# A change to a kernel

A Trainium2 kernel in raw Bass. Each change is traced through the code before it is run; then its result is given, and at the end why.

## The inputs

From the reference program:

~~~python
kernel_name = 'mk_conv_seq_d2_conv_nhwc768_r4_295d19'
~~~

The reference program's inputs, by name, type and shape:

~~~text
x: float32 [1, 48, 48, 192]
L0_conv_qkv_w: float32 [192, 576]
L0_conv_qkv_b: float32 [576]
L0_conv_proj_w: float32 [192, 192]
L0_conv_proj_b: float32 [192]
L0_conv_rel_pos_h: float32 [95, 16]
L0_conv_rel_pos_w: float32 [95, 16]
L0_conv_ln1_g: float32 [192]
L0_conv_ln1_b: float32 [192]
L0_conv_ln2_g: float32 [192]
L0_conv_ln2_b: float32 [192]
L0_conv_mlp_w1: float32 [192, 768]
L0_conv_mlp_b1: float32 [768]
L0_conv_mlp_w2: float32 [768, 192]
L0_conv_mlp_b2: float32 [192]
L1_conv_g1: float32 [192]
L1_conv_be1: float32 [192]
L1_conv_g2: float32 [192]
L1_conv_be2: float32 [192]
L1_conv_w1: float32 [8, 24, 24, 2]
L1_conv_b1: float32 [8, 24, 2]
L1_conv_w2: float32 [8, 24, 24, 2]
L1_conv_b2: float32 [8, 24, 2]
L1_conv_fc1_w: float32 [192, 768]
L1_conv_fc1_b: float32 [768]
L1_conv_fc2_w: float32 [768, 192]
L1_conv_fc2_b: float32 [192]
~~~

## The kernel

This version passes the check below. Parts that the changes do not touch are left out, as marked.

~~~python
from contextlib import ExitStack
import concourse.bass as bass
from concourse import mybir
F32 = mybir.dt.float32
F16 = mybir.dt.float16
ALU = mybir.AluOpType
ACT = mybir.ActivationFunctionType
AX = mybir.AxisListType.X
ds = bass.ds
S = 48
N = S * S
C = 192
# ... lines 13 to 17 left out
NT = N // T
CT = 4
NC = NT // CT
CW = CT * T
HID = 4 * C
HM = HID // 128
KT = N // 128
QW = 2 * CW
NQ = N // QW
STEPS = NQ * KT
GS = STEPS // NQ
MP = 5
MW = 464
GT = KT // NQ
GU = GT * MP
LEAD = 15
H3 = 3
OR = 6
OT = S // OR
# ... lines 37 to 46 left out
WS = 256.0
# ... lines 48 to 53 left out
def norm_chunk(dve, nc, src, stats, mv, rstd, dst, sem, n, dst_free, beside_root=lambda: None):
# ... lines 55 to 68 left out
    for t in range(CT):
        ins = nc.vector.tensor_scalar(dst[:, t, :], src[:, t, :], mv[:, t, 0:1], rstd[:, 1, t:t + 1],
                                      ALU.subtract, ALU.mult)
# ... lines 72 to 75 left out
def build(nc, d, out):
    ctx = ExitStack()
    with ctx:
        def sb(name, shape, dt=F32, where=ctx):
            return where.enter_context(nc.sbuf_tensor(name, shape, dt))
        def sem(name):
            return ctx.enter_context(nc.semaphore(name))
        def norm_sems(name):
            return {k: sem(f"{name}_{k}") for k in ("stats", "mean", "var", "rstd", "out")}
        kq_d = nc.dram_tensor("kq_d", (2, 2, C, N), F16).ap()
        qw_d = nc.dram_tensor("qw_d", (2, C, N), F16).ap()
        rel_d = nc.dram_tensor("rel_d", (2, NH, S, 2, N), F16).ap()
        m_d = nc.dram_tensor("m_d", (2, QW), F16).ap()
        u1_d = nc.dram_tensor("u1_d", (S, 2, KF, C), F32).ap()
        x3_d = nc.dram_tensor("x3_d", (N, C), F32).ap()
# ... lines 91 to 100 left out
        w_up = [sb("w_up0", [C2, 2, 2, HID], F16)]
        w_dn = [sb("w_dn0", [128, 2, HM, C], F16)]
# ... lines 103 to 116 left out
        with ExitStack() as r:
            qc0, kc0 = (sb(n, [128, N], F16, r) for n in ("qc0", "kc0"))
# ... lines 119 to 135 left out
        with ExitStack() as r:
            stage = [[sb(f"stage_{part}{i}", [2 * S, H3, N], F16, r) for part in ("hi", "lo")] for i in range(2)]
# ... lines 138 to 141 left out
        ka = sb("ka", [128, 2, N], F16)
        qv = sb("qv", [128, 2, NV, QW], F16)
        qc1, kc1 = (sb(n, [128, N], F16) for n in ("qc1", "kc1"))
        qc, kc = (qc0, qc1), (kc0, kc1)
        spare = sb("spare", [128, 2 * N], F16)
        with ExitStack() as r:
            stage.append([sb(f"stage_{part}2", [2 * S, H3, N], F16, r) for part in ("hi", "lo")])
        with ExitStack() as r:
            q96 = [sb(f"q96_{k}", [2 * S, 2, H3, N], F16, r) for k in ("h", "w")]
            stat1 = sb("stat1", [2 * S, S, 2 * S], F16, r)
            stat = [sb("stat0", [2 * S, S, 2 * S], F16, r), stat1]
        with ExitStack() as r:
            sb("below_hi3", [128, 2 * H3 * N], F16, r)
            hi3 = sb("stage_hi3", [2 * S, H3, N], F16, r)
            sb("below_lo3", [128, H3 * N + 2 * S * S], F16, r)
            stage.append([hi3, sb("stage_lo3", [2 * S, H3, N], F16, r)])
        with ExitStack() as r:
            v_ext = sb("v_ext", [128, 2, KT, 32], F32, r)
            prob = sb("prob", [128, 4, QW], F32, r)
            o_sb = sb("o_sb", [128, 2, CW], F32, r)
            w_up_f = [sb(f"w_up_f{i}", [C2, 2, HID], F32, r) for i in range(2)]
            w_dn_f = [sb(f"w_dn_f{i}", [128, HM, C], F32, r) for i in range(2)]
        with ExitStack() as r:
            hid_f = sb("hid_f", [128, HM, CW], F32, r)
        f_x = sb("f_x", [C2, 2, KG, 2, S])
        f_a = sb("f_a", [C2, 2, KG, 2, S])
        f_r = sb("f_r", [C2, 2, KG, 2, S])
        f_y = sb("f_y", [2 * S, KG, C])
        f_c = sb("f_c", [2 * S, KG, C])
        f_o = sb("f_o", [2 * S, KG, C])
        f_u = sb("f_u", [2 * S, KG, C])
        h1 = sb("h1", [T, CT, C])
        hid = sb("hid", [128, HM, 2, CW], F16)
        u_sb = sb("u_sb", [4 * KF, CT, C])
        w_up.append(sb("w_up1", [C2, 2, 2, HID], F16))
        w_dn.append(sb("w_dn1", [128, 2, HM, C], F16))
        xnt_f = sb("xnt_f", [C2, 2, CW])
        y_sb = sb("y_sb", [T, CT, C])
        f_in = sb("f_in", [2 * S, 2, KG, C])
        at_t = sb("at_t", [C2 + 1, 2, CW])
        ps = ctx.enter_context(nc.psum_tensor("ps", [128, 8, 512], F32))
        first_in = sem("first_in")
        consts = sem("consts")
        sel_in = sem("sel_in")
        fw_zero = sem("fw_zero")
        fw_neg = sem("fw_neg")
        w_mlp_in = sem("w_mlp_in")
        w_scaled = sem("w_scaled")
        w_hi = sem("w_hi")
        w_pair = sem("w_pair")
        x_hi = sem("x_hi")
        x_lo = sem("x_lo")
        exponent = sem("exponent")
        ones_row = sem("ones_row")
        rel_in = [sem("rel_in0"), sem("rel_in1")]
        mask_in = sem("mask_in")
        halves = sem("halves")
        rel_h16 = sem("rel_h16")
        stat_done = sem("stat_done")
        x_in = [sem("x_in0"), sem("x_in1")]
        ln1 = norm_sems("ln1")
        t1_ps = sem("t1_ps")
        xnt_ok = sem("xnt_ok")
        kq_ps = sem("kq_ps")
        kq_hi = sem("kq_hi")
        kq_lo = sem("kq_lo")
        v_ps = sem("v_ps")
        v_ok = sem("v_ok")
        k_out = [sem("k_out0"), sem("k_out1")]
        q_rows_out = [sem("q_rows_out0"), sem("q_rows_out1")]
        qw_ok = sem("qw_ok")
        kqw_out = [sem("kqw_out0"), sem("kqw_out1")]
        qh_in = [sem(f"qh_in{i}") for i in range(NC // 2)]
        qw_in = sem("qw_in")
        op_ps = sem("op_ps")
        op_hi = sem("op_hi")
        op_lo = sem("op_lo")
# ... lines 219 to 224 stand in the diff
        k_in = [sem("k_in0"), sem("k_in1")]
        qv_in = [sem("qv_in0"), sem("qv_in1")]
        wk_ok = sem("wk_ok")
        rel_pair = sem("rel_pair")
        v_one = sem("v_one")
        at_one = sem("at_one")
        v_in = sem("v_in")
        unit_ps = sem("unit_ps")
        unit_ok = sem("unit_ok")
        mx_red = sem("mx_red")
        m_out = sem("m_out")
        s_ps = sem("s_ps")
        p_ok = sem("p_ok")
        pv_ps = sem("pv_ps")
        o_ok = sem("o_ok")
        den_ok = sem("den_ok")
        at_ps = sem("at_ps")
        att_ok = sem("att_ok")
        xr_in = sem("xr_in")
        pr_ps = sem("pr_ps")
        x1_ok = sem("x1_ok")
        x1b_ok = sem("x1b_ok")
        ln2 = norm_sems("ln2")
        t2_ps = sem("t2_ps")
        xn2_ok = sem("xn2_ok")
        up0 = {k: sem(f"mlp0_{k}") for k in ("up_ps", "act", "hi", "lo", "dn_ps", "sum")}
        up1 = {k: sem(f"mlp1_{k}") for k in ("up_ps", "act", "hi", "lo", "dn_ps", "sum")}
        ln3 = norm_sems("ln3")
        h1_mul = sem("h1_mul")
        h1_ok = sem("h1_ok")
        r3_ok = sem("r3_ok")
        fw_ps = sem("fw_ps")
        u_ok = sem("u_ok")
        u_out = sem("u_out")
        f_in_ok = [sem("f_in0"), sem("f_in1")]
        fh_ps = sem("fh_ps")
        fx_ok = sem("fx_ok")
        f1_ps = sem("f1_ps")
        fa_ok = sem("fa_ok")
        fr_ok = sem("fr_ok")
        f2_ps = sem("f2_ps")
        fy_ok = sem("fy_ok")
        fc_ok = sem("fc_ok")
        fo_ok = sem("fo_ok")
        fi_ps = sem("fi_ps")
        fu_ok = sem("fu_ok")
        fu_out = sem("fu_out")
        u2_in = sem("u2_in")
        iw_ps = sem("iw_ps")
        x3_ok = sem("x3_ok")
        x3b_ok = sem("x3b_ok")
        x3_out = sem("x3_out")
        x3t_in = [sem("x3t_in0"), sem("x3t_in1")]
        ln4 = norm_sems("ln4")
        t4_ps = sem("t4_ps")
        xn4_ok = sem("xn4_ok")
        y_out = sem("y_out")
        block = ctx.enter_context(nc.Block())
        x_t = d["x"].rearrange("(t p) c -> p t c", p=T)
        NCONST = [0]
        FIRST = 16 * 5
        def load(eng, dst, src):
            eng.dma_start(dst, src, allow_slow_non_contiguous=True).then_inc(consts, 16)
            NCONST[0] += 16
        def load_weights(eng):
            load(eng, w_proj[C2:C2 + 1, 1, :], d["L0_conv_proj_b"].rearrange("(o c) -> o c", o=1))
            load(eng, w_proj[0:C2, :, :], d["L0_conv_proj_w"].rearrange("(k p) n -> p k n", p=C2))
            for i, bu in enumerate(("L0_conv_mlp_b1", "L1_conv_fc1_b")):
                load(eng, b_up[i][:, :], d[bu].rearrange("(m p) -> p m", p=128))
            load(eng, gain[1][:, :], d["L0_conv_ln2_g"].rearrange("(k p) -> p k", p=C2))
            load(eng, shift[1][:, :], d["L0_conv_ln2_b"].rearrange("(k p) -> p k", p=C2))
            load(eng, gain[2][:, :], d["L1_conv_g2"].rearrange("(k p) -> p k", p=C2))
            load(eng, shift[2][:, :], d["L1_conv_be2"].rearrange("(k p) -> p k", p=C2))
            for i, nm in enumerate(("L0_conv_mlp_b2", "L1_conv_g1", "L1_conv_be1", "L1_conv_fc2_b")):
                load(eng, rows[:, i, :], d[nm].rearrange("(o c) -> o c", o=1).to_broadcast([128, C]))
        def load_transforms(eng):
            load(eng, dft_w[:, :], d["c_dft_w"])
            load(eng, idft_w[:, :], d["c_idft_w"])
            load(eng, dft_h[:, :, :], d["c_dft_h"])
            load(eng, f_b1[:, :, :].rearrange("p r k -> p (r k)"), d["f_b1"].rearrange("r (k p) -> p (r k)", p=C2))
            for r in range(2):
                load(eng, f_b2[r * S:(r + 1) * S, :], d["f_b2"][r:r + 1, :].to_broadcast([S, C]))
        def load_filters(eng, layer):
            eng.wait_ge(fw_zero, 1)
            for b in range(NB):
                p0 = (b % 4) * BS
                load(eng, f_w[p0:p0 + BS, layer, b // 4, :, p0:p0 + BS],
                     d["f_w"][layer, :, b].rearrange("r k o -> k r o"))
        def wait_consts(eng):
            eng.wait_ge(consts, ALL_CONSTS)
        ALL_CONSTS = 16 * (2 + 4 + 2 + 4 + 3 + 1 + 2 + 2 * NB)
# ... lines 316 to 321 stand in the diff
                k = x // 6 * 5 + x % 6 + LEAD
                if x % 6 < 5:
                    if not (last and k // GU >= NQ - 1):
                        at[x].append(("max", k // GU + 1, k % GU))
                elif k % GU == GROUP_K and not (last and k // GU >= NQ):
                    at[x].append(("mt", k // GU, 0))
            for q in range(NQ):
                if not (first and q == 0):
                    at[2 * q * GS + 11].append(("out", q - 1, 0))
            return at
        def chunk_of(x, c):
            return x[:, ds(c, 1), :, :, :].rearrange("p o k l t -> p (o k) l t")
        def is_at(n, head):
            return isinstance(n, int) and n == head
        def units_of(n):
            return units(is_at(n, 0), is_at(n, NH - 1))
        def flat(n):
            return [u for x in range(2 * STEPS) for u in units_of(n)[x]]
        before = [("max", 0, k) for k in range(GU)] + [("max", 1, k) for k in range(LEAD)]
        before.insert(GU + 1, ("mt", 0, 0))
        U_HEAD = len(flat(1))
        U_ALL = len(before) + len(flat(0)) + (NH - 2) * U_HEAD + len(flat(NH - 1)) + 1
        PAIRS = STEPS // 2
        def units_before(n):
            return len(before) + (0 if is_at(n, 0) else n * U_HEAD - 1)
        def units_to(n, kind, group):
            return units_before(n) + [u[:2] for u in flat(n)].index((kind, group)) + 1
        FREE_BANK = 2
        M_STEP = 13
        def ring_slot(n, p, u):
            if is_at(n, NH - 1) and flat(n)[u][:2] == ("out", 1):
                return FREE_BANK
            return (len(before) + (0 if is_at(n, 0) else p * U_HEAD - 1) + u) % RING
        def s4(p, s):
            return (p * STEPS + s) % 4
        RING = 3
        assert U_HEAD % RING == 0 and MW * (MP - 1) < N <= MW * MP <= 512 * MP
        POOL_TILES = 4
        AT_SLOT, PROJECT_SLOT, NORM_SLOT = 64, 72, 92
        OP_ORDER = [(s, i) for tiles in (range(5), range(5, OT)) for s in (0, 2) for i in tiles]
        OP_ORDER += [(s, i) for s in (1, 3) for i in range(OT)]
        STAGE_OF = (0, 2, 1, 3)
        def op_done(s, i):
            return OP_ORDER.index((s, i)) + 1
        def operand_tiles(s, i):
            b = 2 * (OP_ORDER.index((s, i)) % 4)
            if s % 2 == 0:
                o = [x[:, :, i * OR * S:(i + 1) * OR * S].rearrange("p n (b y) -> p b n y", b=2) for x in stage[STAGE_OF[s]]]
                return o, ps[0:2 * S, b:b + 2, 0:9 * S].rearrange("p b (n y) -> p b n y", n=H3)
            o = [x[:, :, :].rearrange("p n (h w) -> p (n h) w", w=S)[:, :, i * OR:(i + 1) * OR]
                 .rearrange("p x (b y) -> p x b y", b=2) for x in stage[STAGE_OF[s]]]
            return o, ps[0:2 * S, b:b + 2, 0:9 * S].rearrange("p b (y x) -> p x b y", y=3)
        @block.sync
        def _(sp):
            def load_x(c):
                wait_used(sp, ln1["out"], c - 1)
                sp.dma_start(xin2[c % 2][:, :, :], x_t[:, c * CT:(c + 1) * CT, :]).then_inc(x_in[c % 2], 16)
            def load_q96(k, c2):
                cols = slice(2 * c2 * CW, 2 * (c2 + 1) * CW)
                for r, part in enumerate((0, 1, 0)):
# ... lines 382 to 418 left out
                      .then_inc((k_out if i < 2 else q_rows_out)[c % 2], 16)
                if c in (2, 4):
                    load_q_rows(c // 2 - 1)
                sp.wait_ge(qw_ok, c * 2 + 2)
                for i in range(2):
                    dst = qw_d[:, i * C2:(i + 1) * C2, c * CW:(c + 1) * CW]
                    sp.dma_start(dst.rearrange("l p t -> p l t"), khlw[:, c % 2, i, :, :]).then_inc(kqw_out[c % 2], 16)
                if c in (2, 4):
                    load_q_columns(c // 2 - 1)
            load_q_rows(NC // 2 - 1)
            load_q_columns(NC // 2 - 1)
            sp.dma_start(sel[:, :, :], d["c_sel"]).then_inc(sel_in, 16)
            def load_c(n, p, step=None):
                parts = [(qc[p][0:HD, :], kq_d[1, 0:1, ds(n * HD, HD), :]),
                         (kc[p][0:HD, :], kq_d[0, 0:1, ds(n * HD, HD), :])]
                for ab in range(2):
                    parts.append((qc[p][HD + ab * S:HD + (ab + 1) * S, :], rel_d[ab, ds(n, 1), :, 0, :]))
                for i, (dst, src) in enumerate(parts):
                    if step is not None:
                        sp.wait_ge(s_ps, step + i)
                    sp.dma_start(dst, src.rearrange("o p t -> (o p) t")).then_inc(c_in[p], 16)
            def load_k(n, p, step=None):
                for r, part in enumerate((0, 0, 1)):
                    if step is not None:
                        sp.wait_ge(s_ps, step + r)
                    sp.dma_start(ka[r * HD:(r + 1) * HD, p, :],
                                 kq_d[0, part:part + 1, ds(n * HD, HD), :].rearrange("o p t -> (o p) t"))\
                      .then_inc(k_in[p], 16)
            def load_qv(n, q, b, step=None):
                def rows(ab, i):
                    return rel_d[ab, ds(n, 1), i * R3:(i + 1) * R3, :, q * QW:(q + 1) * QW]\
                        .rearrange("o r h t -> (r h) o t").to_broadcast([2 * R3, 3, QW])
                v3 = qv[:, b, :, :].rearrange("p (i j) t -> p i j t", j=3)
                parts = [(qv[r * HD:(r + 1) * HD, b, :, :],
                          kq_d[1, part:part + 1, ds(n * HD, HD), q * QW:(q + 1) * QW]
                          .rearrange("o p t -> p o t").to_broadcast([HD, NV, QW]))
                         for r, part in enumerate((0, 1, 0))]
                for i in range(3):
                    r = 3 * HD
                    parts.append((v3[r:r + 2 * R3, i, :, :], rows(0, i)))
                    r += 2 * R3
                    parts.append((v3[r:r + 2 * R3, :, i, :], rows(1, i)))
                for i, (dst, src) in enumerate(parts):
                    if step is not None:
                        wait_used(sp, s_ps, step + i)
                    sp.dma_start(dst, src).then_inc(qv_in[b], 16)
            def m_through_dram(n, p, q, count):
                b = (p + q) % 2
                sp.wait_ge(unit_ok, count)
                sp.dma_start(m_d[b].rearrange("(k t) -> k t", t=128), mneg[:, :]).then_inc(m_out, 16)
                sp.wait_ge(m_out, 16 * (n * NQ + q + 1))
                sp.dma_start(qv[QR:QR + 1, b, :, :],
                             m_d[b:b + 1, :].unsqueeze(1).to_broadcast([1, NV, QW])).then_inc(qv_in[b], 16)
            def period(n, p):
                last = is_at(n, NH - 1)
                for q in range(1, NQ):
                    step = n * STEPS + (q - 1) * GS
                    load_qv(n, q, (p + q) % 2, step)
                    m_through_dram(n, p, q, units_to(n, "mt", q))
                    if q == 1 and not last:
# ... lines 479 to 502 stand in the diff
                for k in range(2):
                    for h in range(2):
                        r = 3 * HD + 2 * R3 * k + h
                        sp.dma_start(ka[r:r + 2 * R3 - 1:2, p, :], d["c_onehot"][(2 * k + h) * R3:(2 * k + h + 1) * R3, :])\
                          .then_inc(onehot_k_in[p], 16)
                sp.dma_start(ka[QR:QR + 1, p, :], d["c_onehot"][4 * R3:4 * R3 + 1, :]).then_inc(onehot_k_in[p], 16)
            def load_first_c():
                for dst, src in ((qc, kq_d[1]), (kc, kq_d[0])):
                    sp.dma_start(dst[0][0:HD, :], src[0, 0:HD, :]).then_inc(c_in[0], 16)
            onehot_c(0)
            for c in range(2):
                sp.wait_ge(k_out[c], 32 * NC // 2)
            load_first_c()
            sp.wait_ge(op_lo, op_done(0, 3))
            store_rel(0, slice(0, N // 2))
            sp.wait_ge(op_lo, op_done(0, OT - 1))
            sp.dma_start(qc[0][HD:HD + S, :], stage[0][0][0:S, 0, :]).then_inc(c_in[0], 16)
            store_rel(0, slice(N // 2, N))
            sp.wait_ge(op_lo, op_done(1, OT - 1))
            sp.dma_start(qc[0][HD + S:HD + 2 * S, :], stage[2][0][0:S, 0, :]).then_inc(c_in[0], 16)
            store_rel(1, i0=0, i1=1, done=q_first)
            sp.wait_ge(q_out[0], ROW_STORES)
            sp.wait_ge(c_in[0], 64)
            load_k(0, 0)
            onehot_k(0)
# ... lines 528 to 542 stand in the diff
                sp.dma_start(w_up_f[i][:, :, :], d[up].rearrange("(k p) n -> p k n", p=C2)).then_inc(w_mlp_in, 16)
                sp.wait_ge(s_ps, step + 2)
                sp.dma_start(w_dn_f[i][:, :, :], d[dn].rearrange("(k p) n -> p k n", p=128)).then_inc(w_mlp_in, 16)
            def two_periods(i):
                period(2 * i, 0)
                period(2 * i + 1, 1)
            for i in range(NH // 2 - 1):
                two_periods(i)
            period(NH - 2, 0)
            period(NH - 1, 1)
            def load_xr(c):
                wait_used(sp, x1_ok, c)
                sp.dma_start(xin[:, :, :], x_t[:, ds(c * CT, CT), :]).then_inc(xr_in, 16)
            u1_t = u1_d.rearrange("(t a) r k c -> (a r k) t c", a=2)
            u2_t = u2_d.rearrange("(t a) r k c -> (a r k) t c", a=2)
            def store_u1(c):
                sp.wait_ge(u_ok, c + 1)
                sp.dma_start(u1_t[:, ds(c * CT, CT), :], u_sb[:, :, :]).then_inc(u_out, 16)
            def block0(c, more):
                if more:
                    load_xr(c + 1)
                if not is_at(c, 0):
                    store_u1(c - 1)
            load_xr(0)
            chunks(block0)
            store_u1(NC - 1)
            sp.wait_ge(u_out, 16 * NC)
            def f_load(g):
                for r in range(2):
                    sp.dma_start(f_in[r * S:(r + 1) * S, g % 2, :, :],
                                 u1_d[:, r, ds(g * KG, KG), :]).then_inc(f_in_ok[g % 2], 16)
            def f_store(g):
                sp.wait_ge(fu_ok, g + 1)
                for r in range(2):
                    sp.dma_start(u2_d[:, r, ds(g * KG, KG), :],
                                 f_u[r * S:(r + 1) * S, :, :]).then_inc(fu_out, 16)
            f_load(0)
            f_load(1)
            for g in range(G):
                if g + 2 < G:
                    sp.wait_ge(fh_ps, g + 1)
                    f_load(g + 2)
                f_store(g)
            sp.wait_ge(fu_out, 32 * G)
            def load_u2(c):
                wait_used(sp, iw_ps, c)
                sp.dma_start(u_sb[:, :, :], u2_t[:, ds(c * CT, CT), :]).then_inc(u2_in, 16)
            def store_out(c):
                sp.wait_ge(up1["sum"], c + 1)
                sp.dma_start(out[c * CW:(c + 1) * CW, :].rearrange("(j p) c -> p j c", p=128), y_o[:, :, :])\
                  .then_inc(y_out, 16)
            def to_wide_tiles(c):
                rows_c = x3_d[c * CW:(c + 1) * CW, :]
                sp.wait_ge(x3_ok, c + 1)
                sp.dma_start(rows_c.rearrange("(t p) c -> p t c", p=T), x1[:, ds(c * CT, CT), :]).then_inc(x3_out, 16)
                sp.wait_ge(x3_out, 16 * (c + 1))
                sp.dma_start(x3t[:, c % 2, :, :], rows_c.rearrange("(j p) c -> p j c", p=128))\
                  .then_inc(x3t_in[c % 2], 16)
            def block1(c, more):
                if more:
                    load_u2(c + 1)
                if not is_at(c, 0):
                    store_out(c - 1)
                if more:
                    to_wide_tiles(c + 1)
            load_u2(0)
            to_wide_tiles(0)
            chunks(block1)
            store_out(NC - 1)
            sp.wait_ge(y_out, 16 * NC)
        @block.gpsimd
        def _(pool):
            nc.gpsimd.memset(rstd[:, 2, :], -0.5).then_inc(exponent, 1)
            pool.wait_ge(exponent, 1)
            for i in range(2):
                nc.gpsimd.memset(xnk[i][C2:C2 + 1, :, :], 1.0)
                ins = nc.gpsimd.memset(xnt[i][C2:C2 + 1, :, :], 1.0)
            ins.then_inc(ones_row, 1)
            pool.wait_ge(ones_row, 1)
            nc.gpsimd.memset(f_w[:, :, :, :, :], 0.0).then_inc(fw_zero, 1)
            def columns_first(c):
                wait_used(pool, kqw_out[c % 2], 32 * (c // 2))
                for i in range(2):
                    pool.wait_ge(kq_lo, 4 * c + 3 + i)
                    nc.gpsimd.tensor_copy(khlw[:, c % 2, i, :, :].rearrange("p l (w h) -> p l w h", w=S),
                                          khl[:, c % 2, 2 + i, :, :].rearrange("p l (h w) -> p l w h", w=S))\
                      .then_inc(qw_ok, 1)
            norm_root(pool, nc, rstd, ln1, 0)
            norm_root(pool, nc, rstd, ln1, 1)
            pool.wait_ge(mask_in, 16)
            pool.wait_ge(ln1["rstd"], 2)
            nc.gpsimd.memset(mask[4 * HD:6 * HD, 2:3], -1.0).then_inc(halves, 1)
            pool.wait_ge(halves, 1)
            nc.gpsimd.tensor_copy(half_of[:, 1:2], mask[:, 0:1])
            nc.gpsimd.tensor_scalar(half_of[:, 0:1], mask[:, 0:1], -1.0, 1.0, ALU.mult, ALU.add).then_inc(halves, 1)
            for c in range(NC):
                if c + 2 < NC:
                    norm_root(pool, nc, rstd, ln1, c + 2)
                columns_first(c)
            pool.wait_ge(op_ps, 4 * OT)
            pool.wait_ge(q_first, 32)
            pool.wait_ge(q_rest, 32)
            nc.gpsimd.memset(v_ext[:, :, :, HD:HD + 1], 1.0)
            nc.gpsimd.memset(v_ext[:, :, :, HD + 1:32], 0.0).then_inc(v_one, 1)
            pool.wait_ge(v_one, 1)
            pool.wait_ge(v_ok, 3 * NC)
            def copy_v(n, p):
                nc.gpsimd.tensor_copy(v_ext[:, p, :, 0:HD],
# ... lines 651 to 676 stand in the diff
                    pool.wait_ge(sems["hi"], c * HM + m + 1)
                    nc.gpsimd.tensor_tensor(hid[:, m, 1, :], hid_f[:, m, :], hid[:, m, 0, :],
                                            ALU.subtract).then_inc(sems["lo"], 1)
            def bias_into(c, row, norm, done):
                pool.wait_ge(norm["out"], c + 1)
                x1_c = x1[:, ds(c * CT, CT), :]
                nc.gpsimd.tensor_tensor(x1_c, x1_c, rows[0:T, row:row + 1, :].to_broadcast([T, CT, C]),
                                        ALU.add).then_inc(done, 1)
            def block0(c, more):
                lo_of_hidden(c, up0, range(POOL_TILES))
                if more:
                    norm_root(pool, nc, rstd, ln2, c + 1)
                    bias_into(c + 1, 0, ln2, x1b_ok)
                if not is_at(c, 0):
                    skip(c - 1)
                norm_root(pool, nc, rstd, ln3, c)
            def skip(c):
                pool.wait_ge(h1_ok, c + 1)
                nc.gpsimd.tensor_tensor(r3[:, ds(c * CT, CT), :], h1[:, :, :], y_sb[:, :, :],
                                        ALU.add).then_inc(r3_ok, 1)
            norm_root(pool, nc, rstd, ln2, 0)
            bias_into(0, 0, ln2, x1b_ok)
            chunks(block0)
            skip(NC - 1)
            def bias_into_wide(c):
                pool.wait_ge(x3t_in[c % 2], 16 * (c // 2 + 1))
                x = x3t[:, c % 2, :, :]
                nc.gpsimd.tensor_tensor(x, x, rows[:, 3:4, :].to_broadcast([128, 3, C]), ALU.add).then_inc(x3b_ok, 1)
            def block1(c, more):
                if more:
                    norm_root(pool, nc, rstd, ln4, c + 1)
                pool.wait_ge(up1["lo"], (c + 1) * HM)
                bias_into_wide(c)
            norm_root(pool, nc, rstd, ln4, 0)
            chunks(block1)
        @block.scalar
        def _(act):
            act.wait_ge(exponent, 1)
            nc.scalar.activation(f_wn[:, 0, 0:CT], rstd[:, 2, :], ACT.Copy)
            act.wait_ge(first_in, FIRST)
            nc.scalar.activation(w_qkv[0:C2, :, C:2 * C], w_qkv[0:C2, :, C:2 * C], ACT.Copy, scale=SCALE)
            nc.scalar.activation(w_qkv[C2:C2 + 1, 1, C:2 * C], w_qkv[C2:C2 + 1, 1, C:2 * C], ACT.Copy,
                                 scale=SCALE).then_inc(wk_ok, 1)
            def in_key_order(x):
                return x.rearrange("p (j a b) -> p a j b", j=3, b=R3)
            def gain_bias(c):
                act.wait_ge(t1_ps, c + 1)
                wait_used(act, v_ps, c - 1)
                for k in range(2):
                    nc.scalar.activation(xnt[c % 2][0:C2, k, :], ps[0:C2, k, 0:CW], ACT.Identity,
                                         bias=shift[0][:, k:k + 1], scale=gain[0][:, k:k + 1])
                    nc.scalar.activation(in_key_order(xnk[c % 2][0:C2, k, :]),
                                         ps[0:C2, k, 0:CW].rearrange("p (a j b) -> p a j b", j=3, b=R3),
                                         ACT.Identity, bias=shift[0][:, k:k + 1],
                                         scale=gain[0][:, k:k + 1]).then_inc(xnt_ok, 1)
            gain_bias(0)
            def table_hi(i):
                act.wait_ge(rel_in[i], 16)
                nc.scalar.activation(rel_hi[i][:, :, :], rel[i][:, :, :], ACT.Copy).then_inc(rel_h16, 1)
            def table(i, e):
# ... lines 737 to 759 left out
            act.dma_start(m_d[0].rearrange("(k t) -> k t", t=128), mneg[:, :]).then_inc(m_out, 16)
            act.wait_ge(m_out, 16)
# ... lines 762 to 764 left out
            act.wait_ge(q_rest, 32)
# ... lines 766 to 769 left out
            def norm_transposed(c, i, ps_sem, done, bank=4):
                act.wait_ge(ps_sem, c + 1)
                wait_used(act, x_lo, c + i * NC)
                for k in range(2):
                    nc.scalar.activation(xnt_f[:, k, :], ps[0:C2, bank + k, 0:CW], ACT.Identity,
                                         bias=shift[1 + i][:, k:k + 1], scale=gain[1 + i][:, k:k + 1])\
                      .then_inc(done, 1)
                act.wait_ge(done, 2 * c + 2)
                nc.scalar.activation(chunk_of(xnt_all, c)[:, :, 0, :], xnt_f[:, :, :], ACT.Copy).then_inc(x_hi, 1)
            def period(n, p):
                for s in range(STEPS):
                    act.wait_ge(s_ps, n * STEPS + s + 1)
                    if not (is_at(n, 0) and s < 4):
# ... lines 783 to 786 left out
                    if s == 1 and not is_at(n, 0):
                        out_group(n - 1, 1 - p, NQ - 1)
                    elif s % GS == 1 and s > 1:
                        out_group(n, p, s // GS - 1)
                    if is_at(n, NH - 1):
# ... lines 792 to 795 left out
            def out_group(n, p, q):
                par = (NQ * p + q) % 2
# ... lines 798 to 800 left out
                elif q == 1 and not is_at(n, 0):
                    act.wait_ge(unit_ps, units_to(n, "out", -1))
                elif q == 0 and not is_at(n, 0):
# ... lines 804 to 814 left out
            out_group(NH - 1, 1, NQ - 1)
            def gelus(c, i, sems, between):
                wait_used(act, sems["lo"], c * HM)
                def hi(m):
                    act.wait_ge(sems["act"], c * HM + m + 1)
                    nc.scalar.activation(hid[:, m, 0, :], hid_f[:, m, :], ACT.Copy).then_inc(sems["hi"], 1)
                for m in range(HM):
# ... lines 822 to 824 left out
                    nc.scalar.activation(hid_f[:, m, :], ps[:, m % 2, 0:CW], ACT.Gelu,
                                         bias=b_up[i][:, m:m + 1], scale=1 / WS).then_inc(sems["act"], 1)
                    if m == 1:
                        wait_used(act, sems["dn_ps"], c)
                    if m > 0:
                        hi(m - 1)
                hi(HM - 1)
# ... lines 832 to 878 left out
        def _(pe):
# ... lines 880 to 924 left out
            def op_tile(s, i):
                g, tile = s // 2, OP_ORDER.index((s, i))
                if tile >= 4:
                    pe.wait_ge(op_lo, tile - 3)
                for j in range(OR):
                    r, bank = OR * i + j, ps[0:2 * S, 2 * (tile % 4) + j // 3, 0:9 * S]
                    if s % 2 == 0:
                        x = q96[0][:, g, :, r * S:(r + 1) * S]
                        o = bank.rearrange("p (n y) -> p n y", n=H3)[:, :, (j % 3) * S:(j % 3 + 1) * S]
# ... lines 934 to 944 left out
            pe.wait_ge(op_lo, 4 * OT)
            pe.wait_ge(onehot_c_in[0], 16)
            def ring_unit(n, p, unit, count, slot):
                kind, group, k = unit
                other = group // NQ % 2 if group > 0 else 0
                hp, q = (p + other) % 2, group % NQ
                if kind == "max" and is_at(n, 0) and group == NQ and k == 0:
# ... lines 952 to 954 left out
                if not (isinstance(count, int) and count < RING):
                    ends = is_at(n, NH - 1) and kind == "out" and group > 0
                    pe.wait_ge(unit_ok, count - (0 if ends else RING - 1))
                if kind == "max":
                    qt, w = q * GT + k // MP, k % MP * MW
                    end = min(w + MW, N)
                    mm_quarters(slot, end - w, qc[hp][0:HD + 2 * S, qt * 128:(qt + 1) * 128],
                                kc[hp][0:HD + 2 * S, w:end]).then_inc(unit_ps, 1)
                elif kind == "mt":
                    pe.wait_ge(mx_red, n * NQ + group + 1)
                    nc.tensor.matmul(ps[0:GT, slot, 0:128], mx[:, q * GT:(q + 1) * GT], ident[:, :],
                                     start=True, stop=True, tile_position=(0, 0)).then_inc(unit_ps, 1)
                else:
                    pe.wait_ge(o_ok, n * NQ + group + 1)
                    for t in range(CT):
                        for c in range(0, T, 32):
                            ins = nc.tensor.matmul(ps[c:c + 32, slot, t * 2 * (HD + 1):(t + 1) * 2 * (HD + 1)],
                                                   o_sb[:, (NQ * p + group) % 2, t * T + c:t * T + c + 32],
# ... lines 973 to 988 left out
            def norm_transposed(c, norm, done, bank=4):
                pe.wait_ge(norm["out"], c + 1)
                transposes(xh2[0], bank).then_inc(done, 1)
# ... lines 992 to 996 left out
            def scores(n, p, s, j):
                k0, q = (s % GS) * 128, s // GS
                if j == 0 and (s >= 2 or not is_at(n, 0)):
# ... lines 1000 to 1007 left out
            def values(n, p, s):
                q = s // GS
                pe.wait_ge(p_ok, n * STEPS + s + 2)
                if s % GS == 0 and not (is_at(n, 0) and q == 0):
                    pe.wait_ge(o_ok, n * NQ + q)
# ... lines 1013 to 1020 left out
            def period(n, p):
                at, u = units_of(n), 0
                if is_at(n, 1):
                    pe.wait_ge(onehot_k_in[1], 80)
                pe.wait_ge(k_in[p], 48 * ((n // 2) + 1))
                def slot_units(x):
                    nonlocal u
                    if is_at(n, NH - 1):
# ... lines 1029 to 1040 left out
                for s in range(0, STEPS, 2):
# ... lines 1042 to 1048 left out
                    if s == 0 and not is_at(n, 0):
                        values(n - 1, 1 - p, STEPS - 2)
                    if s == 0:
                        pe.wait_ge(v_in, n + 1)
# ... lines 1053 to 1064 left out
            def up(c, i, sems, before_tile):
                x = chunk_of(xnt_all, c)
                def hi_products(m):
                    wait_used(pe, sems["act"], c * HM + m - 1 if m > 1 or not is_at(c, 0) else 0)
                    for k in range(2):
                        for part in range(2):
                            mm(ps[:, m % 2, 0:CW], w_up[i][:, k, part, m * 128:(m + 1) * 128], x[:, k, 0, :],
                               start=(k == 0 and part == 0), stop=False)
                def lo_products(m):
                    for k in range(2):
                        ins = mm(ps[:, m % 2, 0:CW], w_up[i][:, k, 0, m * 128:(m + 1) * 128], x[:, k, 1, :],
# ... lines 1076 to 1088 left out
            def down(c, i, sems, half_way):
                W, late = (T, (1, 3)) if i == 0 else (128, (1,))
                def hi_products(t, tiles):
                    for m in tiles:
                        for part in range(2):
                            mm(down_tile(t), hid[:, m, 0, t * W:(t + 1) * W], w_dn[i][:, part, m, :],
                               start=(m == 0 and part == 0), stop=False)
                def lo_products(t):
                    for m in range(HM):
                        ins = mm(down_tile(t), hid[:, m, 1, t * W:(t + 1) * W], w_dn[i][:, 0, m, :],
# ... lines 1099 to 1103 left out
                for tiles in (range(HM - 2), range(HM - 2, HM - 1), range(HM - 1, HM)):
                    pe.wait_ge(sems["hi"], c * HM + tiles.stop)
# ... lines 1106 to 1109 left out
                pe.wait_ge(sems["lo"], (c + 1) * HM)
# ... lines 1111 to 1124 left out
            def block0(c, more):
                def project_next():
                    if is_at(c, 0):
                        ring_unit(NH - 1, 1, ("out", NQ - 1, 0), U_ALL - 1, FREE_BANK)
# ... lines 1129 to 1131 left out
                if is_at(c, 0):
# ... lines 1133 to 1140 left out
            pe.wait_ge(w_pair, 4)
# ... lines 1142 to 1214 left out
        def _(dve):
# ... lines 1216 to 1221 left out
            def table_parts(i):
                dve.wait_ge(rel_h16, i + 1)
                dve.wait_ge(halves, 1)
                nc.vector.scalar_tensor_tensor(out=rel_hi[i][:, :, :], in0=rel_hi[i][:, :, :],
                                               scalar=mask[:, 2:3], in1=rel[i][:, :, :],
                                               op0=ALU.mult, op1=ALU.add).then_inc(rel_pair, 1)
            for c in range(NC):
# ... lines 1229 to 1232 left out
                for i in range(4):
                    dve.wait_ge(kq_hi, 4 * c + i + 1)
                    lo, hi, x = khl[:, c % 2, i, 1, :], khl[:, c % 2, i, 0, :], ps[0:C2, 2 + i, 0:CW]
                    nc.vector.tensor_tensor(lo, x, hi, ALU.subtract).then_inc(kq_lo, 1)
# ... lines 1237 to 1242 left out
            for tile, (s, i) in enumerate(OP_ORDER):
                dve.wait_ge(op_hi, tile + 1)
                (out_hi, out_lo), x = operand_tiles(s, i)
                nc.vector.tensor_tensor(out_lo, x, out_hi, ALU.subtract).then_inc(op_lo, 1)
# ... lines 1247 to 1249 left out
            def lo_of_input(c, i):
                dve.wait_ge(x_hi, i * NC + c + 1)
                x = chunk_of(xnt_all, c)
                nc.vector.tensor_tensor(x[:, :, 1, :], xnt_f[:, :, :], x[:, :, 0, :], ALU.subtract).then_inc(x_lo, 1)
# ... lines 1254 to 1263 left out
            def ring_unit(n, p, unit, count, slot):
                kind, group, k = unit
                q = group % NQ
                dve.wait_ge(unit_ps, count + 1)
                if kind == "max":
                    if k == 0:
                        wait_used(dve, mx_red, 0 if is_at(n, 0) and group < NQ else n * NQ + group - 2)
                    nc.vector.tensor_reduce(mx_p[:, q * GT + k // MP, k % MP:k % MP + 1], ps[:, slot, 0:min(MW, N - k % MP * MW)], AX,
# ... lines 1272 to 1276 left out
                elif kind == "mt":
                    if not (is_at(n, 0) and group == 0):
                        dve.wait_ge(m_out, 16 * (n * NQ + group))
                    nc.vector.tensor_scalar(mneg[:, :], ps[0:GT, slot, 0:128], -1.0, None,
                                            ALU.mult).then_inc(unit_ok, 1)
                else:
# ... lines 1283 to 1287 left out
                    dve.wait_ge(den_ok, n * NQ + group + 1)
                    a = attn[:, 2 * CT * q:2 * CT * (q + 1), ds(head * HD, HD)]
                    nc.vector.tensor_tensor(a.rearrange("p (h t) c -> p h t c", h=2), o[:, :, :, 0:HD],
                                            r.unsqueeze(3).to_broadcast([T, 2, CT, HD]),
                                            ALU.mult).then_inc(unit_ok, 1)
            def period(n, p):
                for u, unit in enumerate(flat(n)):
                    if is_at(n, NH - 1) and unit[:2] == ("out", 1):
# ... lines 1296 to 1307 left out
            ring_unit(NH - 1, 1, ("out", NQ - 1, 0), U_ALL - 1, FREE_BANK)
            wait_consts(dve)
            def mlp_sum(c, sems, res_ok, free):
# ... lines 1311 to 1313 left out
                nc.vector.scalar_tensor_tensor(out=y_sb[:, :, :].rearrange("p (a b) c -> p a (b c)", a=2),
                                               in0=ps[0:T, 2:4, 0:2 * C], scalar=1 / WS,
                                               in1=x1[:, ds(c * CT, CT), :].rearrange("p (a b) c -> p a (b c)", a=2),
                                               op0=ALU.mult, op1=ALU.add).then_inc(sems["sum"], 1)
            def lo_of_hidden(c, sems, tiles):
                for m in tiles:
                    dve.wait_ge(sems["hi"], c * HM + m + 1)
                    nc.vector.tensor_tensor(hid[:, m, 1, :], hid_f[:, m, :], hid[:, m, 0, :],
                                            ALU.subtract).then_inc(sems["lo"], 1)
            def block0(c, more):
# ... lines 1324 to 1335 left out
                nc.vector.tensor_tensor(h1[:, :, :], xh2[1][:, :, :],
                                        rows[0:T, 1:2, :].to_broadcast([T, CT, C]), ALU.mult).then_inc(h1_mul, 1)
# ... lines 1338 to 1341 left out
            for g in range(G):
                dve.wait_ge(fa_ok, g + 1)
                wait_used(dve, f2_ps, g)
                nc.vector.tensor_scalar(f_r[:, :, :, 0, :], f_a[:, :, :, 1, :], -1.0, None, ALU.mult)
# ... lines 1346 to 1355 left out
                nc.vector.tensor_tensor(f_o[:, :, :], f_y[:, :, :], f_c[:, :, :], ALU.subtract).then_inc(fo_ok, 1)
# ... lines 1357 to 1366 left out
            def block1(c, more):
# ... lines 1368 to 1379 left out
                nc.vector.scalar_tensor_tensor(out=y[:, 0:2 * C], in0=ps[:, 2, 0:2 * C], scalar=1 / WS,
                                               in1=x3[:, 0:2 * C], op0=ALU.mult, op1=ALU.add)
                nc.vector.scalar_tensor_tensor(out=y[:, 2 * C:3 * C], in0=ps[:, 3, 0:C], scalar=1 / WS,
                                               in1=x3[:, 2 * C:3 * C], op0=ALU.mult, op1=ALU.add)\
# ... lines 1384 to 1392 left out
def constants():
# ... lines 1394 to 1405 left out
    rh, rw = rh.reshape(N), rw.reshape(N)
    x = np.arange(R3)[:, None]
    row, col = rh % R3 == x, rw % R3 == x
    c["c_onehot"] = np.concatenate([row, row, col, col, np.ones((1, N))]).astype(np.float16)
# ... lines 1410 to 1436 left out
def kernel(**inputs):
# ... lines 1438 to 1441 left out
    arrays = {"x": np.ascontiguousarray(inputs["x"]).reshape(N, C),
# ... lines 1443 to 1456 left out
    out = nc.dram_tensor("out_0", (N, C), F32, kind="ExternalOutput").ap()
# ... lines 1458 to 1460 left out
~~~

## The check

Each version is built for the chip and then run in the instruction-level simulator with its race detector on. The run must end, and the outputs must be finite and agree with the reference within bounds. A version can fail by a data race, a semaphore race, a deadlock, NaN or inf, wrong values, a read of memory that it has not written, or a refusal by the build. The simulator fills memory that was never written with NaN and refuses most reads of bytes that still belong to an earlier tile. The race detector takes semaphore waits and drains, with what follows from them, as order. Queue order serves between TensorE's matmuls and transposes, except in the row-tile case below; on another engine it does not order a compute instruction's write after an earlier compute instruction's read, whatever the distance. It also counts as data races, when nothing orders them, two engines on one PSUM bank and 32-partition quadrant, reads included; two matmuls from different row tiles of one tiling mode into one bank and quadrant; and two Pool instructions in which different Q7 cores both read or both write the same 16 partitions, the cores being counted from each operand's start partition. A wait on an engine's compute instruction covers its earlier compute instructions. Most reads of SBUF or PSUM bytes last written under another tensor's name are refused, padding included.

## Change 1, to the kernel above

~~~diff
--- before.py
+++ after.py
@@ -219,6 +219,7 @@
         q_out = [sem("q_out0"), sem("q_out1")]
         q_first = sem("q_first")
         q_rest = sem("q_rest")
+        q_cols = sem("q_cols")
         onehot_k_in = [sem("onehot_k_in0"), sem("onehot_k_in1")]
         onehot_c_in = [sem("onehot_c_in0"), sem("onehot_c_in1")]
         c_in = [sem("c_in0"), sem("c_in1")]
@@ -316,6 +317,7 @@
         assert GU * 6 == 2 * GS * 5
         GROUP_K = LEAD % 5 + 5
         ROW_STORES = 16 * 4
+        LATE_STORES = 16 * 2 * H3
         def units(first, last):
             at = {x: [] for x in range(2 * STEPS)}
             for x in range(2 * STEPS):
@@ -479,24 +481,34 @@
                         load_k(n + 1, 1 - p, step + M_STEP)
                     if q == 2 and not last and not is_at(n, NH - 2):
                         load_c(n + 2, p, step + M_STEP)
-                    if is_at(n, 0):
+                    if n < 2:
+                        store_late(n * NQ + q - 1)
+                    if is_at(n, 2):
                         load_mlp(q - 1, step + M_STEP + 3)
-                    if is_at(n, 1) and q == 1:
+                    if is_at(n, 3) and q == 1:
                         load_weights(sp)
-                    if is_at(n, 1) and q == 2:
+                    if is_at(n, 3) and q == 2:
                         load_transforms(sp)
-                    if is_at(n, 2):
+                    if is_at(n, 4):
                         load_filters(sp, q - 1)
                 if last:
                     return
                 load_qv(n + 1, 0, 1 - p, n * STEPS + (NQ - 1) * GS)
                 m_through_dram(n + 1, 1 - p, 0, units_to(n, "mt", NQ))
+                if n < 2:
+                    store_late(n * NQ + NQ - 1)
+                if is_at(n, 1):
+                    sp.wait_ge(q_cols, LATE_STORES)
+                    sp.wait_ge(q_out[1], LATE_STORES)
             def store_rel(s, cols=slice(0, N), i0=0, i1=H3, done=None):
                 first_head = 2 * H3 * (s // 2)
                 heads = rel_d[s % 2, first_head + 2 * i0:first_head + 2 * i1]
                 for hl in range(2):
                     sp.dma_start(heads[:, :, hl, cols].rearrange("(i e) r t -> (e r) i t", e=2),
                                  stage[STAGE_OF[s]][hl][:, i0:i1, cols]).then_inc(done or q_out[s // 2], 16)
+            def store_late(k):
+                s, done = ((3, q_cols), (2, q_out[1]))[k // H3]
+                store_rel(s, i0=k % H3, i1=k % H3 + 1, done=done)
             def onehot_c(p):
                 sp.dma_start(kc[p][HD:HD + 2 * S, :], d["c_onehot_c"]).then_inc(onehot_c_in[p], 16)
             def onehot_k(p):
@@ -528,15 +540,12 @@
             sp.wait_ge(q_first, 32)
             load_qv(0, 0, 0)
             store_rel(1, i0=1, done=q_rest)
-            store_rel(2, slice(0, N // 2))
-            store_rel(2, slice(N // 2, N))
+            sp.wait_ge(q_rest, 32)
             sp.wait_ge(op_lo, op_done(3, OT - 1))
-            store_rel(3)
-            onehot_k(1)
-            sp.wait_ge(q_rest, 32)
-            sp.wait_ge(q_out[1], ROW_STORES + 32)
+            sp.wait_ge(m_out, 16)
             onehot_c(1)
             load_c(1, 1)
+            onehot_k(1)
             def load_mlp(i, step):
                 up, dn = (("L0_conv_mlp_w1", "L0_conv_mlp_w2"), ("L1_conv_fc1_w", "L1_conv_fc2_w"))[i]
                 sp.wait_ge(s_ps, step)
@@ -651,26 +660,31 @@
                                       v_all[:, ds(n, 1), :, :].rearrange("p o j c -> p (o j) c")).then_inc(v_in, 1)
             copy_v(0, 0)
             copy_v(1, 1)
-            pool.wait_ge(q_out[1], ROW_STORES + 32)
+            pool.wait_ge(q_cols, LATE_STORES)
             pool.wait_ge(v_in, 2)
             nc.gpsimd.memset(at_t[C2:C2 + 1, 1, :], 1.0).then_inc(at_one, 1)
             pool.wait_ge(at_one, 1)
-            pool.wait_ge(w_mlp_in, 64)
-            for w in w_up_f + w_dn_f:
-                nc.gpsimd.tensor_scalar(w[:, :, :], w[:, :, :], WS, None, ALU.mult).then_inc(w_scaled, 1)
-            pool.wait_ge(w_scaled, 4)
-            for i in range(2):
-                for f, hi in ((w_up_f[i], w_up[i][:, :, 0, :]), (w_dn_f[i], w_dn[i][:, 0, :, :])):
-                    nc.gpsimd.tensor_copy(hi, f[:, :, :]).then_inc(w_hi, 1)
-            pool.wait_ge(w_hi, 4)
-            for i in range(2):
-                for f, hi, lo in ((w_up_f[i], w_up[i][:, :, 0, :], w_up[i][:, :, 1, :]),
-                                  (w_dn_f[i], w_dn[i][:, 0, :, :], w_dn[i][:, 1, :, :])):
-                    nc.gpsimd.tensor_tensor(lo, f[:, :, :], hi, ALU.subtract).then_inc(w_pair, 1)
+            def split_weights():
+                pool.wait_ge(v_in, 4)
+                pool.wait_ge(w_mlp_in, 64)
+                for w in w_up_f + w_dn_f:
+                    nc.gpsimd.tensor_scalar(w[:, :, :], w[:, :, :], WS, None, ALU.mult).then_inc(w_scaled, 1)
+                pool.wait_ge(w_scaled, 4)
+                for i in range(2):
+                    for f, hi in ((w_up_f[i], w_up[i][:, :, 0, :]), (w_dn_f[i], w_dn[i][:, 0, :, :])):
+                        nc.gpsimd.tensor_copy(hi, f[:, :, :]).then_inc(w_hi, 1)
+                pool.wait_ge(w_hi, 4)
+                for i in range(2):
+                    for f, hi, lo in ((w_up_f[i], w_up[i][:, :, 0, :], w_up[i][:, :, 1, :]),
+                                      (w_dn_f[i], w_dn[i][:, 0, :, :], w_dn[i][:, 1, :, :])):
+                        nc.gpsimd.tensor_tensor(lo, f[:, :, :], hi, ALU.subtract).then_inc(w_pair, 1)
+                pool.wait_ge(w_pair, 4)
             for i in range(1, NH // 2):
                 for p in range(2):
                     pool.wait_ge(pv_ps, (2 * i + p - 1) * PAIRS)
                     copy_v(2 * i + p, p)
+                if i == 1:
+                    split_weights()
             wait_consts(pool)
             def lo_of_hidden(c, sems, tiles=range(HM)):
                 for m in tiles:
~~~

### Trace

1. The diff, in order.
 - It adds semaphore `q_cols` and constant `LATE_STORES`.
 - In `period`, `store_late` is called after q = 1 and 2 and at the end of heads 0 and 1. `load_mlp` moves from head 0 to head 2, `load_weights` and `load_transforms` from head 1 to 3, and `load_filters` from head 2 to 4.
 - Head 1 ends with waits on `q_cols` and `q_out[1]`.
 - `store_late(k)` stores one third of rel table s=3 or s=2, from `stage[3]` or `stage[1]`, into `rel_d`.
 - The start-up loses `store_rel(2)`, `store_rel(3)` and the wait `q_out[1] >= ROW_STORES + 32`. It gains `m_out >= 16`, and `onehot_k(1)` moves last.
 - On Pool, the `at_t` memset waits on `q_cols`, and the weight split moves behind `copy_v(3, 1)`.

2. Sizes. S=48, N=2304, C=192. The shown slices fit HD=16 and NH=12. With T=96: CW=384, QW=768, NQ=3, KT=18, STEPS=54, GS=18. `LATE_STORES` = 16*2*3 = 96. `ROW_STORES + 32` = 96 was the old total for three `store_rel` calls of two DMAs each.

3. Counts of the late stores. Head 0 calls k = 0, 1, 2, and head 1 calls k = 3, 4, 5. Each call issues two DMAs of 16. k//3 = 0 selects (3, `q_cols`), and k//3 = 1 selects (2, `q_out[1]`). Each semaphore therefore ends at exactly 96. The loop on `sp` uses Python integers, so `n < 2` is decided while building. A full-total wait cannot be met by a partial DMA set. The counts agree.

4. Do readers of heads 6 to 11 see the stores? `first_head` is 6 for s=2 and s=3. The first reader is `load_c(6, 0)`, issued in head 4, and then `load_qv(6, 0, ...)` at the end of head 5. Both follow the two waits that close head 1 on the same issuing sequencer. The Trainium skill's page "DMA: Bandwidth & Descriptors" says the full completion increment means the data has landed. The DRAM side is ordered.

5. Does Pool deadlock? `copy_v(0,0)` and `copy_v(1,1)` bring `v_in` to 2, enough for PE through head 1. Pool then waits for `q_cols` 96, which needs only head 0 on `sp`. `copy_v(2,0)` waits `pv_ps` 27 and `copy_v(3,1)` waits 54, so `v_in` becomes 4. `split_weights` waits `w_mlp_in` 64, four DMAs issued in head 2, for which `v_in` 3 suffices. `copy_v(4,0)` waits 81 and comes afterwards. No cycle appears.

6. Do the moved MLP loads collide with stage 3? Call R0 the address after `spare`. `v_ext` takes 4608 B, `prob` 12288, `o_sb` 3072, `w_up_f` 2*6144 and `w_dn_f` 2*4608, ending at R0+41472. `stage_hi3` is R0+27648 to R0+41472, so it overlaps `w_up_f1` and `w_dn_f`. The loads now come in head 2, after both final waits of head 1. `stage_lo3` starts at R0+41472+23040 = R0+64512, above these. The `at_t` memset waits for all of `q_cols`. Stage 3 is protected from these writers.

7. Does stage 1 stay alive until its late stores? Its source is `stage[STAGE_OF[2]]` = `stage[1]`. `stage[0]` and `stage[1]` are allocated in an `ExitStack` that closes before `ka`. Relative to the base of `stage_hi0`, each part is 3*2304*2 = 13824 B:
 - `stage_hi0` 0 to 13824, `stage_lo0` to 27648
 - `stage_hi1` 27648 to 41472, `stage_lo1` to 55296

 The permanent tensors that follow, with NV=9:
 - `ka` 9216 B, 0 to 9216
 - `qv` 2*9*768*2 = 27648 B, to 36864 (half b=1 is 23040 to 36864)
 - `qc1` to 41472, `kc1` to 46080, `spare` 9216 to 55296

 The total is exactly the 55296 B of the two stages.

8. Lines 138 to 141 are left out, so could a permanent tensor shift `ka`? The passing code restricts this. It issues `load_qv(0, 0, 0)` before `store_rel(2)`, so half b=0 of `qv` must not touch stage 1. A shift is then at most 4608 B, or so large that `qv` b=0 clears 55296. The wait `c_in[0] >= 64` before `load_k(0, 0)` covers the DMA that copies from `stage[0][0]` into `qc[0]`, a wait that makes sense when `ka` lies on stage 0. The small or zero shift is the consistent reading. Under it, `qv` b=1, `qc1` and `kc1` lie on stage 1. The hidden lines leave only a small doubt.

9. Who writes there before k = 3? In the start-up, `onehot_c(1)` writes `kc1` partitions 16 to 111. `load_c(1, 1)` writes `qc1` and part of `kc1`. They used to stand behind `store_rel(2)` and `q_out[1] >= 96`; both are gone. The new `m_out >= 16` says nothing of a stage 1 store, since none has been issued. In head 0, `load_qv(0, 1, 1)` and, at the end, `load_qv(1, 0, 1)` write `qv` b=1.

10. The first late read of stage 1. In `period(1, 1)` at q=1, `store_late(3)` calls `store_rel(2, i0=0, i1=1)`. It reads `stage_hi1[:, 0, :]`, bytes 27648 to 32256 on partitions 0 to 95. These lie inside `qv` b=1, whose rows 0 to 47 hold the q parts and whose later rows hold rel rows, all written under the name `qv`. k = 5 reads i=2 of `stage_hi1`, 36864 to 41472, exactly `qc1`.

11. Is that a race first, or a stale read? `load_qv(1, 0, 1)` has been consumed by PE before `sp` passes its later `s_ps` and `unit_ok` waits for head 1, so the overwrite and the store are ordered. The store therefore reads bytes belonging to another tensor, which the check refuses. A race does exist later: `load_qv(1, 2, 1)` rewrites `qv` b=1 with no wait on `store_late(3)`. It comes after the refused read.

12. Remaining places. `onehot_k(1)` moved behind `load_c(1, 1)`; PE still waits `onehot_k_in[1] >= 80` for head 1, and 4+1 DMAs give 80. The moved constant loads still total `ALL_CONSTS`. `q_rest` 32 precedes `load_c(1, 1)` as before.

13. Forecast. Semaphore totals, `rel_d` ordering, Pool progress and stage 3 hold up. Stage 1 does not: its bytes become `qv`, `qc1` and `kc1` data before the late stores of table 2 read them, on every schedule. The refused read at `store_late(3)` is met first, ahead of the race with `load_qv(1, 2, 1)` and the wrong rel rows for heads 6 to 11.

Verdict before the run: it reads memory that it has not written, or goes out of bounds (chance of passing: 6 in 100).

### Result

The version read memory that it had not written, or went out of bounds.

~~~text
RuntimeError: Attempt to read data for sbuf tensor stage_hi1 (id: 59) accessed memory that's potentially conflicting with
  - qv (line 80, 
~~~

## Trying a fix

Step 10 found it: `stage_hi1` in the message is the source of `store_late(3)`, whose bytes `qv` has taken over; the message is cut after `qv`. Table 2 must leave `stage[1]` before `onehot_c(1)`, `load_c(1, 1)` and `load_qv(0, 1, 1)`; only table 3 can stay late.

~~~diff
--- before.py
+++ after.py
@@ -482,6 +482,6 @@
                     if q == 2 and not last and not is_at(n, NH - 2):
                         load_c(n + 2, p, step + M_STEP)
-                    if n < 2:
-                        store_late(n * NQ + q - 1)
+                    if is_at(n, 0):
+                        store_late(q - 1)
                     if is_at(n, 2):
                         load_mlp(q - 1, step + M_STEP + 3)
@@ -496,9 +496,8 @@
                 load_qv(n + 1, 0, 1 - p, n * STEPS + (NQ - 1) * GS)
                 m_through_dram(n + 1, 1 - p, 0, units_to(n, "mt", NQ))
-                if n < 2:
-                    store_late(n * NQ + NQ - 1)
+                if is_at(n, 0):
+                    store_late(NQ - 1)
                 if is_at(n, 1):
                     sp.wait_ge(q_cols, LATE_STORES)
-                    sp.wait_ge(q_out[1], LATE_STORES)
             def store_rel(s, cols=slice(0, N), i0=0, i1=H3, done=None):
                 first_head = 2 * H3 * (s // 2)
@@ -508,6 +507,5 @@
                                  stage[STAGE_OF[s]][hl][:, i0:i1, cols]).then_inc(done or q_out[s // 2], 16)
             def store_late(k):
-                s, done = ((3, q_cols), (2, q_out[1]))[k // H3]
-                store_rel(s, i0=k % H3, i1=k % H3 + 1, done=done)
+                store_rel(3, i0=k, i1=k + 1, done=q_cols)
             def onehot_c(p):
                 sp.dma_start(kc[p][HD:HD + 2 * S, :], d["c_onehot_c"]).then_inc(onehot_c_in[p], 16)
@@ -541,5 +539,8 @@
             load_qv(0, 0, 0)
             store_rel(1, i0=1, done=q_rest)
+            store_rel(2, slice(0, N // 2))
+            store_rel(2, slice(N // 2, N))
             sp.wait_ge(q_rest, 32)
+            sp.wait_ge(q_out[1], ROW_STORES)
             sp.wait_ge(op_lo, op_done(3, OT - 1))
             sp.wait_ge(m_out, 16)
~~~

Table 2 is stored by four DMAs, and `q_out[1]` reaches 64 before any write to `kc1`, `qc1` or `qv` half 1. Table 3 still leaves late: three calls in head 0 bring `q_cols` to 96, which head 1 and Pool await. No wait for 96 on `q_out[1]` remains. The risk is a fault hidden by the first one: a left-out writer on stage 3's bytes, or one that relied on the old waits. Chance of passing: 77 in 100.

The patched version passed the check.

The run bears out that table 2's stores had to leave `stage[1]` early, and it passed on the simulator; the patched version was not run on a chip. The patch cures the fault. It gives up the late stores of table 2, half of what the change set out to postpone: head 0 still spreads table 3 over three calls, and head 1 now stores nothing. Neither the kept `m_out` wait nor the moved loads were tested alone. No other printed place needs mending.

## Why change 1 failed

The rule comes from the stated check: most reads of SBUF or PSUM bytes last written under another tensor's name are refused, and this store's is one of them. Before the change, both start-up calls of `store_rel(2, ...)` and the wait `q_out[1], ROW_STORES + 32` stood ahead of `onehot_c(1)`, `load_c(1, 1)` and every load into half 1 of `qv`, so the stores had finished reading before those writes.

A chip would be harmed too (not run): by the code and the layout of step 7, data of `qv`, `qc1` and `kc1` would go into `rel_d` as relative rows of heads 6 to 11.

The trace in hindsight. Steps 7, 9 and 10 decided it, and they hold. The sizes recount: 13824 B per stage part, 27648 B for `qv`, 55296 B in all. Step 8 rested on the left-out lines before `ka`; the message settles that `qv` does overlap `stage_hi1`, though not the exact shift, nor which store was refused. Step 2 inferred HD and NH from the shown slices. Step 11 took PE's wait on `qv_in` as given, and that wait is not printed. Its second fault, `load_qv(1, 2, 1)` rewriting the half while the store may be reading it, is absent from the patched version, which reads stage 1 only in the start-up. No run shows that race.

To carry over. When a DMA store out of a staging buffer is postponed, find which later tensors reuse the buffer's bytes. Check that each of their first writes is still ordered after that store's full semaphore count, by a wait on it or by a wait that follows from one.
